# A change to a kernel

A Trainium2 kernel in raw Bass. Each change is traced through the code before it is run; then its result is given, and at the end why.

## The inputs

From the reference program:

~~~python
kernel_name = 'mk_adj_ffn_d1_adj_r2_2343b5'
~~~

The reference program's inputs, by name, type and shape:

~~~text
x: float32 [2048, 512]
adj: float32 [2048, 2048]
L0_gnn_W: float32 [8, 512, 64]
L0_gnn_a1: float32 [8, 64]
L0_gnn_a2: float32 [8, 64]
L0_gnn_W1: float32 [256, 512]
L0_gnn_b1: float32 [256]
L0_gnn_W2: float32 [128, 256]
L0_gnn_b2: float32 [128]
L0_gnn_W3: float32 [256, 128]
L0_gnn_b3: float32 [256]
L0_gnn_W4: float32 [512, 256]
L0_gnn_b4: float32 [512]
L0_ffn_gate_W: float32 [512, 8]
L0_ffn_gate_b: float32 [8]
L0_ffn_expert_W: float32 [8, 512, 512]
L0_ffn_expert_b: float32 [8, 512]
~~~

## The kernel

This version passes the check below. Parts that the changes do not touch are left out, as marked.

~~~python
from contextlib import ExitStack
import concourse.bass as bass
from concourse import mybir
ALU = mybir.AluOpType
ACT = mybir.ActivationFunctionType
AX = mybir.AxisListType
F32 = mybir.dt.float32
F32R = mybir.dt.float32r
BF16 = mybir.dt.bfloat16
RMAX = bass.bass_isa.ReduceOp.max
P = 128
N = 2048
F = 512
H = 8
D = 64
DX = D + 1
NT = N // P
KF = F // P
CH = 512
NC = N // CH
TC = CH // P
E = 8
# ... lines 23 to 26 left out
ALPHA = 0.2
LN_EPS = 1e-5
GATE_EPS = 1e-4
W_THRES = 0.1
TOPK = 2
NS = (TOPK * N + E * (P - 1)) // P
XR = 3
STEEP = float(2 ** 64)
def layer_kernel(nc, x, adj_t, w, a1, a2, w1, b1, w2, b2, w3, b3, w4, b4,
                 gate_w, gate_b, expert_w, expert_b, ident, head_pick, before, route, prefix, out):
    with ExitStack() as whole:
        def sb(stack, name, shape, dt=F32, side=None):
            return stack.enter_context(nc.sbuf_tensor(name, shape, dt, side=side))
        def ps(stack, name, shape, dt=F32):
# ... lines 41 to 47 stand in the diff
        xn2_d = nc.dram_tensor("xn2_d", (N, F), F32).ap()
        y_d = nc.dram_tensor("y_d", (NS * P, F), F32).ap()
        adj_tiles = adj_t.rearrange("(t p) i -> p t i", p=P)
        sums_kept = ExitStack()
        num = sb(sums_kept, "num", [P, NT, H, DX], side="right")
        colsum = sb(sums_kept, "colsum", [P, H, DX], side="right")
        attention = ExitStack()
        scale = sb(attention, "scale", [P, NT, H, 2])
        adj_bf = sb(attention, "adj_bf", [P, 2, NT, CH], BF16)
        steep_d = sb(attention, "steep_d", [P, NT, H])
        s_rows3 = sb(attention, "s_rows3", [96, N], BF16)
        pick = sb(attention, "pick", [96, H + 1, P], BF16)
        adj_in = sb(attention, "adj_in", [P, 2, CH])
        rows = adj_bf[0:2 * H, 1].rearrange("p t i -> p (t i)").bitcast(F32)[:, 0:N]
        with ExitStack() as st:
            xs = sb(st, "xs", [P, NT, F])
            xt_hi = sb(st, "xt_hi", [P, 2, KF, CH], F32R)
            xt_lo = sb(st, "xt_lo", [P, 2, KF, CH], F32R)
            xn = sb(st, "xn", [P, TC, F])
            adj_in2 = sb(st, "adj_in2", [P, 2, CH])
            w_raw = sb(st, "w_raw", [P, KF, F])
# ... lines 69 to 90 stand in the diff
            wh_done, wh_out, rows_done, rows_out = sem("wh_done"), sem("wh_out"), sem("rows_done"), sem("rows_out")
            ones_done = sem("ones_done")
# ... lines 93 to 107 stand in the diff
                        sp.dma_start((adj_in, adj_in2)[j % 2][:], adj_tiles[:, j * 2:(j + 1) * 2, 0:CH]).then_inc(a0_in[j % 2], 16)
                @block.gpsimd
                def _(pool):
                    pool.memset(half[:], -0.5).then_inc(half_done, 1)
                    pool.memset(eps[:], LN_EPS).then_inc(half_done, 1)
# ... lines 113 to 185 stand in the diff
                    def turn(k):
                        for u in range(TC):
                            pe.wait_ge(xn_done, k * TC + u + 1)
                            for f in range(KF):
                                mm = pe.transpose(p_x[:, f, u * P:(u + 1) * P],
# ... lines 191 to 224 stand in the diff
            dmax = sb(st, "dmax", [P, H])
            dtop = sb(st, "dtop", [P, H])
            ex = sb(st, "ex", [P, 2, NT, H])
            q = sb(st, "q", [P, NT, H])
# ... lines 229 to 256 stand in the diff
                    for t in range(NT):
                        mm = pe.transpose(p_sd[:, t, :], rows[:, t * P:(t + 1) * P], id_sb[0:2 * H, 0:2 * H])
                    mm.then_inc(sd_done, 1)
                    pe.wait_ge(ones_s, 1)
                    for t in range(NT):
                        mm = pe.matmul(p_cs[:], ones[:], num[:, t, :, 0:D], start=(t == 0), stop=(t == NT - 1))
                    mm.then_inc(cs_done, 1)
# ... lines 264 to 270 stand in the diff
                    dve.tensor_reduce(dmax[:], sd[:, :, H:2 * H].rearrange("p t h -> p h t"), AX.X, ALU.max).then_inc(dmax_done, 1)
                    dve.tensor_scalar(steep_d[:], sd[:, :, H:2 * H], STEEP, None, ALU.mult).then_inc(m_step, 1)
                    dve.wait_ge(dtop_done, 1)
                    top = dtop[:].rearrange("p (a h) -> p a h", a=1).broadcast_to([P, NT, H])
                    dve.tensor_tensor(ex[:, 0], sd[:, :, H:2 * H], top, ALU.subtract).then_inc(arg_done, 1)
                    dve.tensor_tensor(q[:], sd[:, :, 0:H], top, ALU.add).then_inc(m_step, 1)
                    dve.wait_ge(m_step, 2)
                    dve.scalar_tensor_tensor(m[:], q[:], ALPHA, q[:], ALU.mult, ALU.max).then_inc(m_step, 1)
# ... lines 279 to 304 stand in the diff
                def _(pool):
# ... lines 306 to 340 stand in the diff
            m1 = sb(st, "m1", [P, NG, JG, CH], BF16)
            m0 = sb(st, "m0", [P, RB, JG, CH], BF16)
            sums = sb(st, "sums", [P, 2, TC, 2, DX])
            fill = sb(st, "fill", [P, CH], BF16)
            empty = sb(st, "empty", [P, TC])
            mean = sb(st, "mean", [P, TC, DX])
            p_acc = ps(st, "p_acc", [P, TC, CH])
            p_s = ps(st, "p_s", [P, 2, CH])
            adj_in_s, conv_done = sem("adj_in_s"), sem("conv_done")
            s_ready, relu_done, m1_ready, m1_used, m0_ready = (
                sem("s_ready"), sem("relu_done"), sem("m1_ready"), sem("m1_used"), sem("m0_ready"))
            tiles_done, acc_read, sums_used, scaled, fill_s = (
                sem("tiles_done"), sem("acc_read"), sem("sums_used"), sem("scaled"), sem("fill_s"))
            DXX = 2 * PARTS * DX
            def heads(eng, body):
                with eng.Fori(0, NC // 2) as cc:
                    for cb in range(2):
                        with eng.Fori(0, H // 2) as hh:
                            for hb in range(2):
                                body((cc * 2 + cb) * H + hh * 2 + hb, cc * 2 + cb, hh * 2 + hb, hb, cb)
            with nc.Block() as block:
                @block.sync
                def _(sp):
                    for c in range(1, NC):
                        with sp.Fori(0, NT // 2) as j:
                            sp.wait_ge(conv_done, (c - 1) * (NT // 2) + 1 + j)
                            sp.dma_start(adj_in[:], adj_tiles[:, bass.ds(j * 2, 2), c * CH:(c + 1) * CH]).then_inc(adj_in_s, 16)
                @block.gpsimd
                def _(pool):
                    pool.sem_inc(conv_done, 1)
                    pool.sem_inc(sums_used, 3)
                    def scale_head(n, c, h, hb):
                        pool.wait_ge(acc_read, TC * n + 2 * TC)
                        pool.tensor_tensor(sums[:, hb], sums[:, hb],
                                           scale[:, c * TC:(c + 1) * TC, h, :].unsqueeze(3).broadcast_to([P, TC, 2, DX]),
                                           ALU.mult).then_inc(scaled, 1)
                        mine = num[:, c * TC:(c + 1) * TC, h, :]
                        pool.wait_ge(scaled, 4 * n + 1)
                        pool.tensor_tensor(mine, sums[:, hb, :, 0, :], sums[:, hb, :, 1, :], ALU.add).then_inc(sums_used, 1)
                        pool.wait_ge(sums_used, n + 4)
                        pool.tensor_scalar(empty[:], num[:, c * TC:(c + 1) * TC, h, D], 0.0, None, ALU.is_equal).then_inc(scaled, 1)
                        pool.wait_ge(scaled, 4 * n + 2)
                        pool.tensor_tensor(mean[:], colsum[:, h:h + 1, :].broadcast_to([P, TC, DX]),
                                           empty[:].unsqueeze(2).broadcast_to([P, TC, DX]), ALU.mult).then_inc(scaled, 1)
                        pool.wait_ge(scaled, 4 * n + 3)
                        pool.tensor_tensor(mine, mine, mean[:], ALU.add).then_inc(scaled, 1)
                    for c in range(NC):
                        if c >= 1 and c < NC - 1:
                            pool.wait_ge(m0_ready, c * H * NG + NG)
                        for h in range(H):
                            if c < NC - 1:
# ... lines 392 to 396 left out
                def _(act):
                    act.sem_inc(relu_done, 2 * NG * JG)
                    def body(n, c, h, hb, cb):
                        act.wait_ge(s_ready, n + 1)
                        for g in range(NG):
                            act.wait_ge(m1_used, n * NG + g + 1)
                            act.wait_ge(m0_ready, n * NG + g + 1)
                            for j in range(JG):
                                t = g * JG + j
                                act.activation(m1[:, g, j, :], p_s[:, hb, :], ACT.Relu, scale=STEEP,
                                               bias=steep_d[:, t, bass.ds(h, 1)]).then_inc(relu_done, 1)
                    heads(act, body)
                @block.vector
                def _(dve):
                    dve.sem_inc(m0_ready, NG)
                    dve.memset(fill[:], 0.0).then_inc(fill_s, 1)
                    def evacuate(n, hb):
                        dve.wait_ge(sums_used, n + 1)
                        for i in range(TC):
                            dve.wait_ge(tiles_done, n * HT + TC + i + 1)
                            dve.tensor_reduce(sums[:, 1 - hb, i], p_acc[:, i, 0:DXX].rearrange("p (m k d) -> p m d k", m=2, k=PARTS),
                                              AX.X, ALU.add).then_inc(acc_read, 1)
                    def body(n, c, h, hb, cb):
                        dve.wait_ge(conv_done, c * (NT // 2) + 1)
                        for g in range(NG):
                            edges = adj_bf[:, cb, g * JG:(g + 1) * JG, :]
                            dve.wait_ge(relu_done, (n * NG + g) * JG + (2 * NG + 1) * JG)
                            dve.tensor_tensor(m1[:, g], m1[:, g], edges, ALU.min).then_inc(m1_ready, 1)
                            dve.wait_ge(tiles_done, (n * NG + g) * TC + TC)
                            dve.wait_ge(m1_ready, n * NG + g + 1)
                            dve.tensor_tensor(m0[:, g % RB], edges, m1[:, g], ALU.subtract).then_inc(m0_ready, 1)
                            if g == 0:
                                evacuate(n, hb)
                    heads(dve, body)
                    evacuate(NC * H, 0)
                @block.tensor
# ... lines 433 to 442 stand in the diff
                                pe.wait_ge(relu_done, n * NG * JG + 2 * NG * JG)
                                pe.matmul(p_s[:, 1 - hb, :], pick[:, bass.ds(h + 1, 1), :].rearrange("p a c -> p (a c)"),
                                          s_rows3[:, bass.ds(c * CH, CH)], start=True, stop=True).then_inc(s_ready, 1)
                            pe.wait_ge(m1_ready, n * NG + g + 1)
                            for i in range(TC):
                                if g == 0:
                                    pe.wait_ge(acc_read, n * TC + i + 1)
                                for j in range(JG):
                                    mm = pe.matmul(p_acc[:, i, 0:DXX // 2], m1[:, g, j, i * P:(i + 1) * P],
                                                   uv[:, g * JG + j, bass.ds(h, 1), 0].rearrange("p a k d -> p (a k d)"),
                                                   start=(g == 0 and j == 0), stop=False, skip_group_check=True)
                            mm.then_inc(m1_used, 1)
                            pe.wait_ge(m0_ready, n * NG + g + 1 + NG)
                            for i in range(TC):
                                for j in range(JG):
                                    mm = pe.matmul(p_acc[:, i, DXX // 2:DXX], m0[:, g % RB, j, i * P:(i + 1) * P],
                                                   uv[:, g * JG + j, bass.ds(h, 1), 1].rearrange("p a k d -> p (a k d)"),
                                                   start=False, stop=(g == NG - 1 and j == JG - 1), skip_group_check=True)
                                mm.then_inc(tiles_done, 1)
# ... lines 462 to 464 left out
        x2 = sb(late, "x2", [P, NT, F])
# ... lines 466 to 471 left out
        ew_raw = sb(raw_kept, "ew_raw", [P, E, KF, F])
        ew_in, small_in, xn2_out = sem("ew_in"), sem("small_in"), sem("xn2_out")
        with ExitStack() as st:
            layers = [("w1", w1, F, F1), ("w2", w2, F1, F2), ("w3", w3, F2, F3), ("w4", w4, F3, F), ("gate", gate_w, F, E)]
# ... lines 476 to 479 left out
            b4_sb = sb(st, "b4_sb", [P, F])
            h_sb = sb(st, "h_sb", [P, TC, F])
            e_sb = sb(st, "e_sb", [P, TC, F])
            et_hi = sb(st, "et_hi", [P, KF, CH], F32R)
            et_lo = sb(st, "et_lo", [P, KF, CH], F32R)
            y_f = sb(st, "y_f", [P, 2, CH])
            y_hi = sb(st, "y_hi", [P, 2, CH], F32R)
            y_lo = sb(st, "y_lo", [P, 2, CH], F32R)
            rden = sb(st, "rden", [P, TC, H])
            stats = sb(st, "stats2", [P, TC, 6])
            mv = sb(st, "mv2", [P, TC, 2])
            rstd = sb(st, "rstd2", [P, TC])
            half = sb(st, "half2", [P, TC])
            eps = sb(st, "eps2", [P, TC])
            p_t = ps(st, "p_t", [P, KF, CH])
            p_m = ps(st, "p_m", [P, 4, CH])
            raw_in = [sem(f"raw_in{i}") for i in range(5)]
            b_in, raw_hi, raw_lo = sem("b_in"), sem("raw_hi"), sem("raw_lo")
            xb_in = [sem(f"xb_in{c}") for c in range(NC)]
            half_s, h_step, exp_s = sem("half_s"), sem("h_step"), sem("exp_s")
            turned, e_hi, e_lo = sem("turned"), sem("e_hi"), sem("e_lo")
            mm_done, y_act, y_cut = sem("mm_done"), sem("y_act"), sem("y_cut")
            xb_s, x2_s, stat_s, mean_s, var_s, rstd_s = (
                sem("xb_s"), sem("x2_s"), sem("stat_s"), sem("mean_s"), sem("var_s"), sem("rstd_s"))
            xn2_s, turned2, n_hi, n_lo, g_done, g_out = (
                sem("xn2_s"), sem("turned2"), sem("n_hi"), sem("n_lo"), sem("g_done"), sem("g_out"))
# ... lines 506 to 510 left out
            def spare(c):
                return num[:, c * TC:(c + 1) * TC].rearrange("p t h d -> p (t h d)")[:, 0:TC * F].rearrange("p (t f) -> p t f", f=F)
            def steps(stage_parts):
                for k in range(NC + 2):
                    for lag, part in stage_parts:
                        if 0 <= k - lag < NC:
                            part(k - lag)
            with nc.Block() as block:
                @block.sync
                def _(sp):
                    for i, (name, src, k, m_) in enumerate(layers):
# ... lines 522 to 528 left out
                    def load(c):
                        sp.wait_ge(h_step, c * 5 + 2)
                        sp.dma_start(spare(c), x_tiles[:, c * TC:(c + 1) * TC, :]).then_inc(xb_in[c], 16)
                        for e in range(c * E // NC, (c + 1) * E // NC):
                            sp.dma_start(ew_raw[:, e], expert_w[e].rearrange("(k p) f -> p k f", p=P)).then_inc(ew_in, 16)
# ... lines 534 to 536 left out
                    steps([(0, load), (2, store_norm)])
                @block.gpsimd
                def _(pool):
                    pool.memset(half[:], -0.5).then_inc(half_s, 1)
                    pool.memset(eps[:], LN_EPS).then_inc(half_s, 1)
                    pool.wait_ge(b_in, 64)
                    pool.wait_ge(half_s, 2)
                    def residual(c):
                        pool.wait_ge(xb_in[c], 16)
                        pool.tensor_tensor(spare(c), spare(c), b4_sb[:].unsqueeze(1).broadcast_to([P, TC, F]), ALU.add).then_inc(xb_s, 1)
                    def deviation(c):
                        pool.wait_ge(mean_s, TC * (c + 1))
                        pool.tensor_tensor(rstd[:], mv[:, :, 1], eps[:], ALU.add).then_inc(var_s, 1)
                        pool.wait_ge(var_s, c + 1)
                        pool.tensor_tensor(rstd[:], rstd[:], half[:], ALU.pow).then_inc(rstd_s, 1)
                    steps([(0, residual), (1, deviation)])
                @block.vector
                def _(dve):
                    for i, (name, src, k, m_) in enumerate(layers):
                        dve.wait_ge(raw_hi, i + 1)
                        dve.tensor_tensor(cut[name][1][:], raw[name], cut[name][0][:].bitcast(F32), ALU.subtract).then_inc(raw_lo, 1)
                    def heads_out(c):
                        mine = num[:, c * TC:(c + 1) * TC]
                        dve.reciprocal(rden[:], mine[:, :, :, D]).then_inc(h_step, 1)
# ... lines 561 to 563 left out
                        dve.tensor_tensor(h_sb[:].rearrange("p t (h d) -> p t h d", h=H), mine[:, :, :, 0:D],
                                          rden[:].unsqueeze(3).broadcast_to([P, TC, H, D]), ALU.mult).then_inc(h_step, 1)
                        dve.wait_ge(h_step, c * 5 + 2)
                        dve.tensor_scalar(e_sb[:], h_sb[:], 0.0, None, ALU.min).then_inc(h_step, 1)
                    def elu(c):
                        dve.wait_ge(exp_s, c + 1)
                        dve.scalar_tensor_tensor(h_sb[:], h_sb[:], 0.0, e_sb[:], ALU.max, ALU.add).then_inc(h_step, 1)
                        dve.wait_ge(h_step, c * 5 + 4)
                        dve.tensor_scalar(h_sb[:], h_sb[:], -1.0, None, ALU.add).then_inc(h_step, 1)
                    def enc_lo(c):
                        for f in range(KF):
                            dve.wait_ge(e_hi, c * KF + f + 1)
                            dve.tensor_tensor(et_lo[:, f, :], p_t[:, f, :], et_hi[:, f, :].bitcast(F32), ALU.subtract).then_inc(e_lo, 1)
                    def hidden_lo(c, first, slots):
                        for n, slot in enumerate(slots, first):
                            dve.wait_ge(y_act, c * 10 + 2 * n + 2)
                            dve.tensor_tensor(y_lo[:, slot, :], y_f[:, slot, :], y_hi[:, slot, :].bitcast(F32), ALU.subtract).then_inc(y_cut, 1)
                    def layer_out(c):
                        dve.wait_ge(xb_s, c + 1)
                        for i in range(TC):
                            dve.wait_ge(mm_done, c * 9 + 6 + i)
                            dve.tensor_tensor(x2[:, c * TC + i, :], p_m[:, i, :], spare(c)[:, i, :], ALU.add).then_inc(x2_s, 1)
                        for i in range(TC):
                            dve.wait_ge(x2_s, c * TC + i + 1)
                            dve.bn_stats(stats[:, i, :], x2[:, c * TC + i, :]).then_inc(stat_s, 1)
                        for i in range(TC):
                            dve.wait_ge(stat_s, c * TC + i + 1)
                            dve.bn_aggr(mv[:, i, :], stats[:, i, :]).then_inc(mean_s, 1)
# ... lines 592 to 635 left out
                def _(pe):
                    pe.wait_ge(raw_lo, len(layers))
                    def product(dst, name, o, k, hi, lo):
                        w_h, w_l = cut[name]
                        for n, (l, r) in enumerate([(w_h, hi), (w_l, hi), (w_h, lo)]):
                            for f in range(k):
                                mm = pe.matmul(dst, l[:, f, o * P:(o + 1) * P], r[:, f, :], start=(n + f == 0), stop=(n == 2 and f == k - 1))
                        return mm
                    def turn(src, done):
                        for f in range(KF):
                            for i in range(TC):
                                mm = pe.transpose(p_t[:, f, i * P:(i + 1) * P], src[:, i, f * P:(f + 1) * P], id_sb[:])
                            mm.then_inc(done, 1)
# ... lines 649 to 668 left out
                    def layer4(c):
# ... lines 670 to 673 left out
                        for i in range(TC):
                            for n, (l, r) in enumerate([(y_hi, w_h), (y_hi, w_l), (y_lo, w_h)]):
                                for f in range(2):
                                    mm = pe.matmul(p_m[:, i, :], l[:, f, i * P:(i + 1) * P], r[:, f, :],
# ... lines 678 to 684 left out
                    def gate(c):
                        pe.wait_ge(n_lo, (c + 1) * KF)
                        w_h, w_l = cut["gate"]
                        for i in range(TC):
                            for n, (l, r) in enumerate([(et_hi, w_h), (et_hi, w_l), (et_lo, w_h)]):
                                for f in range(KF):
                                    mm = pe.matmul(p_m[:, 3, i * E:(i + 1) * E], l[:, f, i * P:(i + 1) * P], r[:, f, :],
# ... lines 692 to 696 left out
        with ExitStack() as st:
            ew_lo = sb(st, "ew_lo", [P, E, KF, F], F32R)
            ew_hi = sb(st, "ew_hi", [P, E, KF, F], F32R)
            xt_hi = sb(st, "xt_hi2", [P, XR, F], F32R)
            xt_lo = sb(st, "xt_lo2", [P, XR, F], F32R)
# ... lines 702 to 754 left out
            with nc.Block() as block:
# ... lines 756 to 790 left out
                def _(act):
                    act.wait_ge(ew_in, 16 * E)
                    def cut_hi(e):
                        act.activation(ew_hi[:, e], ew_raw[:, e], ACT.Copy).then_inc(ewhi_s, 1)
# ... lines 795 to 808 left out
                def _(dve):
# ... lines 810 to 814 left out
                    def cut_lo(e):
                        dve.wait_ge(ewhi_s, e + 1)
                        dve.tensor_tensor(ew_lo[:, e], ew_raw[:, e], ew_hi[:, e].bitcast(F32), ALU.subtract).then_inc(ewlo_s, 1)
# ... lines 818 to 891 left out
                    def lo(s, r):
# ... lines 893 to 913 left out
                def _(pe):
# ... lines 915 to 918 left out
                    for t in range(NT):
                        mm = pe.matmul(counts[:, t + 1:, :], prefix_sb[:, 1, :], sel_bf[:, t:t + 1, :].broadcast_to([P, NT - t, E]),
# ... lines 921 to 924 left out
                    for i in range(2 * NT):
                        mm = pe.matmul(p_r[:, 256:256 + 2 * NS], one_r[:, i, :], one_q[:, i].rearrange("p a s -> p (a s)"),
                                       start=(i == 0), stop=(i == 2 * NT - 1))
                    mm.then_inc(node_done, 1)
                    def turn(k, r):
                        pe.wait_ge(xg_in[r], k * 16 + 16)
                        for f in range(KF):
                            mm = pe.transpose(p_t[:, r, f * P:(f + 1) * P], xg[:, r, f * P:(f + 1) * P], id_sb[:])
                        mm.then_inc(turned3, 1)
                    def body(s, k, r, last):
# ... lines 935 to 939 left out
                        for f in range(KF):
                            hi, lo = xt_hi[:, r, f * P:(f + 1) * P], xt_lo[:, r, f * P:(f + 1) * P]
# ... lines 942 to 944 left out
                            mm = pe.matmul(p_y[:, r, :], lo, w_h, start=False, stop=(f == KF - 1))
# ... lines 946 to 991 left out
~~~

## The check

Each version is built for the chip and then run in the instruction-level simulator with its race detector on. The run must end, and the outputs must be finite and agree with the reference within bounds. A version can fail by a data race, a semaphore race, a deadlock, NaN or inf, wrong values, a read of memory that it has not written, or a refusal by the build. The simulator fills memory that was never written with NaN and refuses most reads of bytes that still belong to an earlier tile. The race detector takes semaphore waits and drains, with what follows from them, as order. Queue order serves between TensorE's matmuls and transposes, except in the row-tile case below; on another engine it does not order a compute instruction's write after an earlier compute instruction's read, whatever the distance. It also counts as data races, when nothing orders them, two engines on one PSUM bank and 32-partition quadrant, reads included; two matmuls from different row tiles of one tiling mode into one bank and quadrant; and two Pool instructions in which different Q7 cores both read or both write the same 16 partitions, the cores being counted from each operand's start partition. A wait on an engine's compute instruction covers its earlier compute instructions. Most reads of SBUF or PSUM bytes last written under another tensor's name are refused, padding included.

## Change 1, to the kernel above

~~~diff
--- before.py
+++ after.py
@@ -41,7 +41,6 @@
             return stack.enter_context(nc.psum_tensor(name, shape, dt))
         def sem(name):
             return whole.enter_context(nc.semaphore(name))
-        carried = sem("carried")
         id_sb = sb(whole, "id_sb", [P, P])
         x_tiles = x.rearrange("(t p) f -> p t f", p=P)
         out_tiles = out.rearrange("(t p) f -> p t f", p=P)
@@ -69,22 +68,26 @@
             w_hi = sb(st, "w_hi", [P, KF, F], F32R)
             w_lo = sb(st, "w_lo", [P, KF, F], F32R)
             a_in = sb(st, "a_in", [P, 2, F])
-            wa_prod = sb(st, "wa_prod", [P, KF, F])
+            wa_prod = sb(st, "wa_prod", [P, 2, KF, F])
             wa = sb(st, "wa", [P, KF, 2 * H])
             wa_hi = sb(st, "wa_hi", [P, KF, 2 * H], F32R)
             wa_lo = sb(st, "wa_lo", [P, KF, 2 * H], F32R)
-            stats = sb(st, "stats", [P, TC, 6])
-            mv = sb(st, "mv", [P, TC, 2])
-            rstd = sb(st, "rstd", [P, TC])
+            stats = sb(st, "stats", [P, NT, 6])
+            mv = sb(st, "mv", [P, NT, 2])
+            rstd = sb(st, "rstd", [P, NT])
             half = sb(st, "half", [P, TC])
             eps = sb(st, "eps", [P, TC])
+            rest = sb(st, "rest", [H, CH])
+            part2 = sb(st, "part2", [H, CH], BF16)
             p_x = ps(st, "p_x", [P, KF, CH])
             p_wh = ps(st, "p_wh", [P, 2, F])
             p_rows = ps(st, "p_rows", [2 * H, CH])
             id_in, w_in, a_in_s = sem("id_in"), sem("w_in"), sem("a_in_s")
-            x_in = [sem("x_in0"), sem("x_in1")]
+            x_in = [sem(f"x_in{k}") for k in range(NC)]
+            stat_done, zero_s, p1_s, rest_s, p2_s = sem("stat_done"), sem("zero_s"), sem("p1_s"), sem("rest_s"), sem("p2_s")
             a0_in, a0_read = [sem("a0_in0"), sem("a0_in1")], sem("a0_read")
             whi_done, wlo_done, wa_step, wa_cut = sem("whi_done"), sem("wlo_done"), sem("wa_step"), sem("wa_cut")
+            wa_sum = sem("wa_sum")
             half_done, var_done, mean_done, rstd_done, xn_done = (
                 sem("half_done"), sem("var_done"), sem("mean_done"), sem("rstd_done"), sem("xn_done"))
             xt_done, xhi_done, xlo_done = sem("xt_done"), sem("xhi_done"), sem("xlo_done")
@@ -93,15 +96,15 @@
             with nc.Block() as block:
                 @block.sync
                 def _(sp):
-                    for g in range(2):
-                        sp.dma_start(xs[:, g * TC:(g + 1) * TC, :], x_tiles[:, g * TC:(g + 1) * TC, :]).then_inc(x_in[g], 16)
+                    def load(k):
+                        sp.dma_start(xs[:, k * TC:(k + 1) * TC, :], x_tiles[:, k * TC:(k + 1) * TC, :]).then_inc(x_in[k], 16)
+                    load(0)
+                    sp.dma_start(w_raw[:], w.rearrange("(k p) c -> p k c", p=P)).then_inc(w_in, 16)
                     sp.dma_start(id_sb[:], ident).then_inc(id_in, 16)
-                    sp.dma_start(w_raw[:], w.rearrange("(k p) c -> p k c", p=P)).then_inc(w_in, 16)
                     sp.dma_start(a_in[:, 0, :], a1.partition_broadcast(P)).then_inc(a_in_s, 16)
                     sp.dma_start(a_in[:, 1, :], a2.partition_broadcast(P)).then_inc(a_in_s, 16)
-                    for g in range(2, NC):
-                        sp.wait_ge(x_in[g % 2], 16)
-                        sp.dma_start(xs[:, g * TC:(g + 1) * TC, :], x_tiles[:, g * TC:(g + 1) * TC, :]).then_inc(x_in[g % 2], 16)
+                    for k in range(1, NC):
+                        load(k)
                     for j in range(NT // 2):
                         if j >= 2:
                             sp.wait_ge(a0_read, j - 1)
@@ -113,73 +116,118 @@
                     pool.memset(num[:, :, :, D:DX], 1.0).then_inc(ones_done, 1)
                     pool.memset(colsum[:, :, D:DX], float(N)).then_inc(ones_done, 1)
                     pool.wait_ge(half_done, 2)
-                    def group(k):
+                    def deviation(k):
+                        mine = rstd[:, k * TC:(k + 1) * TC]
                         pool.wait_ge(mean_done, TC * (k + 1))
-                        pool.tensor_tensor(rstd[:], mv[:, :, 1], eps[:], ALU.add).then_inc(var_done, 1)
+                        pool.tensor_tensor(mine, mv[:, k * TC:(k + 1) * TC, 1], eps[:], ALU.add).then_inc(var_done, 1)
                         pool.wait_ge(var_done, k + 1)
-                        pool.tensor_tensor(rstd[:], rstd[:], half[:], ALU.pow).then_inc(rstd_done, 1)
-                    with pool.Fori(0, NC) as k:
-                        group(k)
+                        pool.tensor_tensor(mine, mine, half[:], ALU.pow).then_inc(rstd_done, 1)
+                    deviation(0)
+                    pool.wait_ge(w_in, 16)
+                    pool.wait_ge(a_in_s, 32)
+                    for i in range(2):
+                        pool.tensor_tensor(wa_prod[:, i], w_raw[:], a_in[:, i:i + 1, :].broadcast_to([P, KF, F]), ALU.mult).then_inc(wa_step, 1)
+                        if i == 0:
+                            deviation(1)
+                    for k in range(2, NC):
+                        deviation(k)
                     for j in range(NT // 2):
                         pool.wait_ge(a0_in[j % 2], 16 * (j // 2 + 1))
                         pool.tensor_scalar(adj_bf[:, 0, j * 2:(j + 1) * 2, :], (adj_in, adj_in2)[j % 2][:], 0.0, None, ALU.is_gt).then_inc(a0_read, 1)
                 @block.vector
                 def _(dve):
-                    def group(gg, b):
-                        k = gg * 2 + b
-                        dve.wait_ge(x_in[b], 16 * (gg + 1))
-                        dve.sem_inc(carried, 1)
+                    def statistics(k):
+                        dve.wait_ge(x_in[k], 16)
+                        tiles = range(k * TC, (k + 1) * TC)
+                        for t in tiles:
+                            dve.bn_stats(stats[:, t, :], xs[:, t, :]).then_inc(stat_done, 1)
+                        for t in tiles:
+                            dve.wait_ge(stat_done, t + 1)
+                            dve.bn_aggr(mv[:, t, :], stats[:, t, :]).then_inc(mean_done, 1)
+                    def normalise(k):
+                        dve.wait_ge(rstd_done, k + 1)
+                        if k:
+                            dve.wait_ge(xt_done, k * KF)
                         for u in range(TC):
-                            dve.bn_stats(stats[:, u, :], xs[:, bass.ds(k * TC + u, 1), :].rearrange("p a f -> p (a f)")).then_inc(wa_step, 1)
-                        for u in range(TC):
-                            dve.wait_ge(wa_step, k * TC + u + 5)
-                            dve.sem_inc(carried, 1)
-                            dve.bn_aggr(mv[:, u, :], stats[:, u, :]).then_inc(mean_done, 1)
-                        dve.wait_ge(rstd_done, k + 1)
-                        for u in range(TC):
-                            xv = xs[:, bass.ds(k * TC + u, 1), :].rearrange("p a f -> p (a f)")
-                            dve.tensor_scalar(xn[:, u, :], xv, mv[:, u, 0:1], rstd[:, u:u + 1], ALU.subtract, ALU.mult).then_inc(xn_done, 1)
+                            t = k * TC + u
+                            dve.tensor_scalar(xn[:, u, :], xs[:, t, :], mv[:, t, 0:1], rstd[:, t:t + 1], ALU.subtract, ALU.mult).then_inc(xn_done, 1)
+                    def cut_lo(k):
                         for f in range(KF):
                             dve.wait_ge(xhi_done, k * KF + f + 1)
-                            dve.tensor_tensor(xt_lo[:, b, f, :], p_x[:, f, :], xt_hi[:, b, f, :].bitcast(F32),
+                            dve.tensor_tensor(xt_lo[:, k % 2, f, :], p_x[:, f, :], xt_hi[:, k % 2, f, :].bitcast(F32),
                                               ALU.subtract).then_inc(xlo_done, 1)
-                    dve.wait_ge(w_in, 16)
-                    dve.wait_ge(a_in_s, 32)
-                    for i in range(2):
-                        if i:
-                            dve.wait_ge(wa_step, 2)
-                        dve.tensor_tensor(wa_prod[:], w_raw[:], a_in[:, i:i + 1, :].broadcast_to([P, KF, F]),
-                                          ALU.mult).then_inc(wa_step, 1)
-                        dve.wait_ge(wa_step, 2 * i + 1)
-                        dve.tensor_reduce(wa[:, :, i * H:(i + 1) * H], wa_prod[:].rearrange("p k (h d) -> p k h d", h=H),
-                                          AX.X, ALU.add).then_inc(wa_step, 1)
+                    def logit_weight(i):
+                        dve.wait_ge(wa_step, i + 1)
+                        dve.tensor_reduce(wa[:, :, i * H:(i + 1) * H], wa_prod[:, i].rearrange("p k (h d) -> p k h d", h=H),
+                                          AX.X, ALU.add).then_inc(wa_sum, 1)
+                    def cut_rows(k):
+                        here = slice(k * CH, (k + 1) * CH)
+                        dve.wait_ge(p1_s, k + 1)
+                        dve.tensor_tensor(rest[:], rows[0:H, here], s_rows3[0:H, here], ALU.subtract).then_inc(rest_s, 1)
+                        dve.wait_ge(rest_s, 4 * k + 1)
+                        if k:
+                            dve.wait_ge(p2_s, k)
+                        dve.tensor_copy(part2[:], rest[:]).then_inc(rest_s, 1)
+                        dve.wait_ge(rest_s, 4 * k + 2)
+                        dve.tensor_tensor(rest[:], rest[:], part2[:], ALU.subtract).then_inc(rest_s, 1)
+                        dve.wait_ge(rest_s, 4 * k + 3)
+                        dve.tensor_copy(s_rows3[64:64 + H, here], rest[:]).then_inc(rest_s, 1)
+                    dve.memzero(s_rows3[:].bitcast(mybir.dt.uint32)).then_inc(zero_s, 1)
+                    statistics(0)
+                    normalise(0)
                     dve.wait_ge(whi_done, 1)
                     dve.tensor_tensor(w_lo[:], w_raw[:], w_hi[:].bitcast(F32), ALU.subtract).then_inc(wlo_done, 1)
-                    dve.wait_ge(wa_step, 4)
+                    cut_lo(0)
+                    statistics(1)
+                    logit_weight(0)
+                    normalise(1)
+                    logit_weight(1)
+                    dve.wait_ge(wa_sum, 2)
                     dve.tensor_copy(wa_hi[:], wa[:]).then_inc(wa_cut, 1)
                     dve.wait_ge(wa_cut, 1)
                     dve.tensor_tensor(wa_lo[:], wa[:], wa_hi[:].bitcast(F32), ALU.subtract).then_inc(wa_cut, 1)
-                    with dve.Fori(0, NC // 2) as gg:
-                        for b in range(2):
-                            group(gg, b)
+                    statistics(2)
+                    for k in range(1, NC):
+                        cut_lo(k)
+                        if k + 1 < NC:
+                            normalise(k + 1)
+                        if k + 2 < NC:
+                            statistics(k + 2)
+                        cut_rows(k - 1)
+                    cut_rows(NC - 1)
                 @block.scalar
                 def _(act):
                     act.wait_ge(w_in, 16)
                     act.activation(w_hi[:], w_raw[:], ACT.Copy).then_inc(whi_done, 1)
-                    def group(gg, b):
-                        k = gg * 2 + b
+                    def cut_hi(k):
                         for f in range(KF):
                             act.wait_ge(xt_done, k * KF + f + 1)
-                            act.activation(xt_hi[:, b, f, :], p_x[:, f, :], ACT.Copy).then_inc(xhi_done, 1)
+                            act.activation(xt_hi[:, k % 2, f, :], p_x[:, f, :], ACT.Copy).then_inc(xhi_done, 1)
+                    def wh_copy(k, tiles):
+                        for u in tiles:
+                            t = k * TC + u
+                            act.wait_ge(wh_done, t + 1)
+                            act.activation(num[:, t, :, 0:D], p_wh[:, u % 2, :].rearrange("p (h d) -> p h d", h=H), ACT.Copy).then_inc(wh_out, 1)
+                    def rows_copy(k):
+                        here = slice(k * CH, (k + 1) * CH)
                         act.wait_ge(rows_done, k + 1)
-                        act.activation(rows[:, bass.ds(k * CH, CH)], p_rows[:], ACT.Copy).then_inc(rows_out, 1)
-                        for u in range(TC):
-                            act.wait_ge(wh_done, k * TC + u + 1)
-                            act.activation(num[:, bass.ds(k * TC + u, 1), :, 0:D].rearrange("p a h d -> p (a h) d"),
-                                           p_wh[:, u % 2, :].rearrange("p (h d) -> p h d", h=H), ACT.Copy).then_inc(wh_out, 1)
-                    with act.Fori(0, NC // 2) as gg:
-                        for b in range(2):
-                            group(gg, b)
+                        act.activation(rows[:, here], p_rows[:], ACT.Copy).then_inc(rows_out, 1)
+                        act.wait_ge(rows_out, k + 1)
+                        act.activation(s_rows3[0:H, here], rows[0:H, here], ACT.Copy).then_inc(p1_s, 1)
+                    def second_part(k):
+                        act.wait_ge(rest_s, 4 * k + 2)
+                        act.activation(s_rows3[32:32 + H, k * CH:(k + 1) * CH], part2[:], ACT.Copy).then_inc(p2_s, 1)
+                    cut_hi(0)
+                    act.wait_ge(zero_s, 1)
+                    for k in range(NC):
+                        wh_copy(k, (0, 1))
+                        if k + 1 < NC:
+                            cut_hi(k + 1)
+                        wh_copy(k, (2, 3))
+                        if k:
+                            second_part(k - 1)
+                        rows_copy(k)
+                    second_part(NC - 1)
                 @block.tensor
                 def _(pe):
                     pe.wait_ge(id_in, 16)
@@ -191,34 +239,34 @@
                                                   xn[:, u, f * P:(f + 1) * P], id_sb[:])
                                 if u == TC - 1:
                                     mm.then_inc(xt_done, 1)
-                    def products(k, b, first):
-                        pe.wait_ge(xlo_done, (k + 1) * KF)
-                        if not first:
-                            pe.wait_ge(rows_out, k)
-                        for n, (l, r) in enumerate([(wa_hi, xt_hi), (wa_hi, xt_lo), (wa_lo, xt_hi)]):
-                            for f in range(KF):
-                                mm = pe.matmul(p_rows[:], l[:, f, :], r[:, b, f, :], start=(n + f == 0), stop=(n == 2 and f == KF - 1))
-                        mm.then_inc(rows_done, 1)
-                        for u in range(TC):
-                            if not (first and u < 2):
+                    def wh(k, tiles):
+                        for u in tiles:
+                            if k * TC + u >= 2:
                                 pe.wait_ge(wh_out, k * TC + u - 1)
                             for f in range(KF):
-                                hi, lo = (t[:, b, f, u * P:(u + 1) * P] for t in (xt_hi, xt_lo))
+                                hi, lo = (t[:, k % 2, f, u * P:(u + 1) * P] for t in (xt_hi, xt_lo))
                                 pe.matmul(p_wh[:, u % 2, :], hi, w_hi[:, f, :], start=(f == 0), stop=False)
                                 pe.matmul(p_wh[:, u % 2, :], hi, w_lo[:, f, :], start=False, stop=False)
                                 mm = pe.matmul(p_wh[:, u % 2, :], lo, w_hi[:, f, :], start=False, stop=(f == KF - 1))
                             mm.then_inc(wh_done, 1)
+                    def logits(k):
+                        if k:
+                            pe.wait_ge(rows_out, k)
+                        for n, (l, r) in enumerate([(wa_hi, xt_hi), (wa_hi, xt_lo), (wa_lo, xt_hi)]):
+                            for f in range(KF):
+                                mm = pe.matmul(p_rows[:], l[:, f, :], r[:, k % 2, f, :], start=(n + f == 0), stop=(n == 2 and f == KF - 1))
+                        mm.then_inc(rows_done, 1)
                     turn(0)
                     pe.wait_ge(wlo_done, 1)
-                    pe.wait_ge(wa_cut, 2)
-                    products(0, 0, True)
-                    pe.wait_ge(xlo_done, KF)
-                    turn(1)
-                    products(1, 1, False)
-                    with pe.Fori(1, NC // 2) as gg:
-                        for b in range(2):
-                            turn(gg * 2 + b)
-                            products(gg * 2 + b, b, False)
+                    for k in range(NC):
+                        pe.wait_ge(xlo_done, (k + 1) * KF)
+                        wh(k, (0, 1))
+                        if k + 1 < NC:
+                            turn(k + 1)
+                        wh(k, (2, 3))
+                        if k == 0:
+                            pe.wait_ge(wa_cut, 2)
+                        logits(k)
         uv = sb(attention, "uv", [P, NT, H, 2, PARTS, DX], BF16)
         with ExitStack() as st:
             sd = sb(st, "sd", [P, NT, 2 * H])
@@ -229,28 +277,33 @@
             m = sb(st, "m", [P, NT, H])
             arg = sb(st, "arg", [P, NT, H, 2])
             ones = sb(st, "ones", [P, P])
-            part2 = sb(st, "part2", [H, N], BF16)
             pick_in = sb(st, "pick_in", [96, (H + 1) * P])
-            wgt = sb(st, "wgt", [P, 2, 2, H, DX])
+            wgt = sb(st, "wgt", [P, 2, 2, 2, H, DX])
             p_sd = ps(st, "p_sd", [P, NT, 2 * H])
             p_cs = ps(st, "p_cs", [P, F])
             sd_done, sd_out, dmax_done, dtop_done = sem("sd_done"), sem("sd_out"), sem("dmax_done"), sem("dtop_done")
             arg_done, m_step, ex_done, scale_done = sem("arg_done"), sem("m_step"), sem("ex_done"), sem("scale_done")
-            rest_s, p1_s, p2_s, zero_s, pick_s, pickb_s = (sem("rest_s"), sem("p1_s"), sem("p2_s"), sem("zero_s"),
-                                                          sem("pick_s"), sem("pickb_s"))
+            pick_s, pickb_s = sem("pick_s"), sem("pickb_s")
             shift_s = sem("shift_s")
             ones_s, cs_done, cs_out = sem("ones_s"), sem("cs_done"), sem("cs_out")
             wgt_done, cut1, rest1, cut2, cut3 = sem("wgt_done"), sem("cut1"), sem("rest1"), sem("cut2"), sem("cut3")
+            def part(t, s, i):
+                return uv[:, bass.ds(t, 1), :, s, i, :].rearrange("p a h d -> p (a h) d")
+            def skewed(eng, ahead_of, behind):
+                ahead_of(0, 0)
+                with eng.Fori(0, NT // 2 - 1) as tt:
+                    for b in range(2):
+                        ahead_of(tt * 2 + b + 1, 1 - b)
+                        behind(tt * 2 + b, b)
+                ahead_of(NT - 1, 1)
+                behind(NT - 2, 0)
+                behind(NT - 1, 1)
             with nc.Block() as block:
                 @block.sync
                 def _(sp):
                     sp.dma_start(pick_in[:], head_pick).then_inc(pick_s, 16)
-                    sp.wait_ge(p1_s, 1)
-                    sp.dma_start(s_rows3[H:H + 1, 0:N - CH], s_rows3[0:1, CH:N]).then_inc(shift_s, 16)
-                    sp.wait_ge(p2_s, 1)
-                    sp.dma_start(s_rows3[32 + H:33 + H, 0:N - CH], s_rows3[32:33, CH:N]).then_inc(shift_s, 16)
-                    sp.wait_ge(rest_s, 4)
-                    sp.dma_start(s_rows3[64 + H:65 + H, 0:N - CH], s_rows3[64:65, CH:N]).then_inc(shift_s, 16)
+                    for q in range(0, 96, 32):
+                        sp.dma_start(s_rows3[q + H:q + H + 1, 0:N - CH], s_rows3[q:q + 1, CH:N]).then_inc(shift_s, 16)
                     sp.wait_ge(shift_s, 48)
                 @block.tensor
                 def _(pe):
@@ -264,7 +317,6 @@
                 @block.vector
                 def _(dve):
                     dve.memset(ones[:], 1.0).then_inc(ones_s, 1)
-                    dve.memzero(s_rows3[:].bitcast(mybir.dt.uint32)).then_inc(zero_s, 1)
                     dve.wait_ge(sd_done, 1)
                     dve.tensor_copy(sd[:], p_sd[:]).then_inc(sd_out, 1)
                     dve.wait_ge(sd_out, 1)
@@ -279,26 +331,18 @@
                     dve.wait_ge(m_step, 3)
                     dve.tensor_tensor(arg[:, :, :, 0], q[:], m[:], ALU.subtract).then_inc(m_step, 1)
                     dve.scalar_tensor_tensor(arg[:, :, :, 1], q[:], ALPHA, m[:], ALU.mult, ALU.subtract).then_inc(m_step, 1)
-                    dve.sem_inc(rest1, 2)
-                    dve.sem_inc(cut3, 2)
-                    with dve.Fori(0, NT) as t:
+                    dve.sem_inc(rest1, 4)
+                    dve.sem_inc(cut3, 4)
+                    def rest_of(t, b):
                         for s in range(2):
                             dve.wait_ge(cut1, 2 * t + s + 1)
                             dve.wait_ge(cut3, 2 * t + s + 1)
-                            first = uv[:, bass.ds(t, 1), :, s, 0, :].rearrange("p a h d -> p (a h) d")
-                            dve.tensor_tensor(wgt[:, 1, s], wgt[:, 0, s], first, ALU.subtract).then_inc(rest1, 1)
+                            dve.tensor_tensor(wgt[:, b, 1, s], wgt[:, b, 0, s], part(t, s, 0), ALU.subtract).then_inc(rest1, 1)
+                    def third_of(t, b):
                         for s in range(2):
                             dve.wait_ge(cut2, 2 * t + s + 1)
-                            second, third = (uv[:, bass.ds(t, 1), :, s, i, :].rearrange("p a h d -> p (a h) d") for i in (1, 2))
-                            dve.tensor_tensor(third, wgt[:, 1, s], second, ALU.subtract).then_inc(cut3, 1)
-                    dve.wait_ge(p1_s, 1)
-                    dve.tensor_tensor(rows[0:H, :], rows[0:H, :], s_rows3[0:H, :], ALU.subtract).then_inc(rest_s, 1)
-                    dve.wait_ge(rest_s, 1)
-                    dve.tensor_copy(part2[:], rows[0:H, :]).then_inc(rest_s, 1)
-                    dve.wait_ge(rest_s, 2)
-                    dve.tensor_tensor(rows[0:H, :], rows[0:H, :], part2[:], ALU.subtract).then_inc(rest_s, 1)
-                    dve.wait_ge(rest_s, 3)
-                    dve.tensor_copy(s_rows3[64:64 + H, :], rows[0:H, :]).then_inc(rest_s, 1)
+                            dve.tensor_tensor(part(t, s, 2), wgt[:, b, 1, s], part(t, s, 1), ALU.subtract).then_inc(cut3, 1)
+                    skewed(dve, rest_of, third_of)
                     dve.wait_ge(cs_done, 1)
                     dve.tensor_copy(colsum[:, :, 0:D], p_cs[:].rearrange("p (h d) -> p h d", h=H)).then_inc(cs_out, 1)
                 @block.gpsimd
@@ -306,35 +350,33 @@
                     pool.wait_ge(dmax_done, 1)
                     pool.partition_all_reduce(dtop[:], dmax[:], P, RMAX).then_inc(dtop_done, 1)
                     pool.wait_ge(ex_done, 2)
-                    with pool.Fori(0, NT) as t:
-                        for s in range(2):
-                            pool.wait_ge(rest1, 2 * t + s + 1)
-                            pool.tensor_tensor(wgt[:, 0, s], num[:, bass.ds(t, 1), :, :].rearrange("p a h d -> p (a h) d"),
-                                               ex[:, s, bass.ds(t, 1), :].rearrange("p a h -> p (a h)").unsqueeze(2).broadcast_to([P, H, DX]),
-                                               ALU.mult).then_inc(wgt_done, 1)
+                    with pool.Fori(0, NT // 2) as tt:
+                        for b in range(2):
+                            for s in range(2):
+                                t = tt * 2 + b
+                                pool.wait_ge(rest1, 2 * t + s + 1)
+                                pool.tensor_tensor(wgt[:, b, 0, s], num[:, bass.ds(t, 1), :, :].rearrange("p a h d -> p (a h) d"),
+                                                   ex[:, s, bass.ds(t, 1), :].rearrange("p a h -> p (a h)").unsqueeze(2).broadcast_to([P, H, DX]),
+                                                   ALU.mult).then_inc(wgt_done, 1)
                 @block.scalar
                 def _(act):
-                    act.wait_ge(zero_s, 1)
-                    act.activation(s_rows3[0:H, :], rows[0:H, :], ACT.Copy).then_inc(p1_s, 1)
                     act.wait_ge(arg_done, 1)
                     act.activation(ex[:, 1], ex[:, 0], ACT.Exp, scale=ALPHA).then_inc(ex_done, 1)
                     act.wait_ge(ex_done, 1)
                     act.activation(ex[:, 0], ex[:, 0], ACT.Exp).then_inc(ex_done, 1)
                     act.wait_ge(m_step, 5)
                     act.activation(scale[:], arg[:], ACT.Exp).then_inc(scale_done, 1)
-                    with act.Fori(0, NT) as t:
+                    def first_of(t, b):
                         for s in range(2):
                             act.wait_ge(wgt_done, 2 * t + s + 1)
-                            act.activation(uv[:, bass.ds(t, 1), :, s, 0, :].rearrange("p a h d -> p (a h) d"),
-                                           wgt[:, 0, s], ACT.Copy).then_inc(cut1, 1)
+                            act.activation(part(t, s, 0), wgt[:, b, 0, s], ACT.Copy).then_inc(cut1, 1)
+                    def second_of(t, b):
                         for s in range(2):
-                            act.wait_ge(rest1, 2 * t + s + 3)
-                            act.activation(uv[:, bass.ds(t, 1), :, s, 1, :].rearrange("p a h d -> p (a h) d"),
-                                           wgt[:, 1, s], ACT.Copy).then_inc(cut2, 1)
+                            act.wait_ge(rest1, 2 * t + s + 5)
+                            act.activation(part(t, s, 1), wgt[:, b, 1, s], ACT.Copy).then_inc(cut2, 1)
+                    skewed(act, first_of, second_of)
                     act.wait_ge(pick_s, 16)
                     act.activation(pick[:], pick_in[:].rearrange("p (h c) -> p h c", h=H), ACT.Copy).then_inc(pickb_s, 1)
-                    act.wait_ge(rest_s, 2)
-                    act.activation(s_rows3[32:32 + H, :], part2[:], ACT.Copy).then_inc(p2_s, 1)
         RB = 2
         HT = NG * TC
         with ExitStack() as st:
@@ -433,10 +475,10 @@
                 def _(pe):
                     pe.sem_inc(m1_used, NG)
                     pe.sem_inc(tiles_done, TC)
+                    pe.matmul(p_s[:, 0, :], pick[:, 0, :], s_rows3[:, 0:CH], start=True, stop=True).then_inc(s_ready, 1)
                     pe.wait_ge(fill_s, 1)
                     for i in range(TC):
                         pe.matmul(p_acc[:, i, :], fill[:, 0:P], fill[:], start=True, stop=True).then_inc(tiles_done, 1)
-                    pe.matmul(p_s[:, 0, :], pick[:, 0, :], s_rows3[:, 0:CH], start=True, stop=True).then_inc(s_ready, 1)
                     def body(n, c, h, hb, cb):
                         for g in range(NG):
                             if g == 1:
~~~

### Trace

1. The diff, in order.
 - `carried` is removed.
 - Projection buffers: `wa_prod` doubles; `stats`, `mv`, `rstd` grow to NT; `rest` [8,512] F32 and `part2` [8,512] BF16 are new. `x_in` becomes four semaphores; `stat_done`, `zero_s`, `p1_s`, `rest_s`, `p2_s`, `wa_sum` are new here.
 - sync: loads reordered, no waits between x loads.
 - gpsimd: per-k `rstd`/`mv` slices, plus the `wa_prod` multiply.
 - vector: statistics, normalise, cut_lo, logit_weight, cut_rows, all unrolled.
 - scalar: cut_hi, wh_copy, rows_copy, second_part.
 - tensor: wh, turn, logits interleaved.
 - Second block: `wgt` doubles, a skewed uv pipeline, shift DMAs without waits, row cutting removed.
 - Third block: the first `p_s` matmul moves before the `fill` matmuls.

2. Space in the first scope, bytes per partition. xs 32768, xt pair 32768, xn 8192, adj_in2 4096, w_raw/w_hi/w_lo 24576, a_in 4096, wa_prod 16384, wa trio 768, stats 384, mv 128, rstd 64, half and eps 32, rest 2048, part2 1024: 127328. Attention: 1024+32768+512+4096+2304+4096 = 44800. num and colsum 35360, id_sb 512. Total 208000, against about 208 KiB = 212992 usable by the Trainium skill's SBUF page. It fits, with about 4,800 to spare. Second scope, with three parts: uv 99840, wgt 16640, small ones 9280, kept 80672, total 206432. It fits as well. PSUM in the first scope: p_x 4 banks, p_wh 2, p_rows 1.

3. Can the loads or Pool go wrong? Each x_in[k] gets one DMA and is waited at 16. `deviation(k)` waits `mean_done` 4(k+1); the slices are disjoint, and the in-place pow waits `var_done` k+1. Pool writes `wa_prod[:, i]` after w_in 16 and a_in_s 32; DVE reads it after `wa_step` i+1. The two halves are distinct, so no reuse exists. Closed.

4. Does `p_x`, `xn` or `xt` reuse hold? `turn(k+1)` follows `xlo_done` (k+1)*4, and each cut_lo follows its xhi, so both readers of p_x are done. `normalise(k)` waits `xt_done` 4k before overwriting xn. `cut_hi(2)` overwrites slot 0 after `wh_done` 6 (u=1 of k=1), and that PE instruction comes after `logits(0)`, the last reader of slot 0. cut_lo(2) inherits this through xhi_done. Closed.

5. Does the first block run to its end? PE: turn(0), wh(0,01), turn(1), wh(0,23), logits(0). DVE reaches `wa_cut` 2 after normalise(1), whose xt_done 4 comes from turn(0). ACT runs cut_hi(0), wh_copy(0,01), cut_hi(1), wh_copy(0,23), rows_copy(0), giving p1_s=1. DVE at k=1 does cut_lo(1), normalise(2) (xt_done 8), statistics(3), cut_rows(0), which needs that p1_s. ACT at k=1 reaches second_part(0), needing rest_s 2, which cut_rows(0) gives. At k=3 cut_rows(2) needs p1_s 3 and cut_rows(3) needs p1_s 4; the latter follows second_part(2) at rest_s 10, inside cut_rows(2). No cycle.

6. Is s_rows3 sound? `memzero` gives zero_s; ACT waits it before its first write, so `p1_s` carries the order to DVE's write of rows 64:72 as well. Rows 8, 40 and 72 are zeroed before the shift DMAs. DVE reads rows[0:8] after p1_s, which follows rows_out. Both SBUF inputs start in quadrant 0. Closed.

7. Is `part2` reused safely? In cut_rows(k), ACT's earlier read is covered by `p2_s` k. DVE's earlier read is instruction 4(k-1)+3 on rest_s, and the wait for rest_s 4k+1 comes before the new write. Closed.

8. Is `rest` reused safely? The last reader in cut_rows(k) is `dve.tensor_copy(s_rows3[64:64 + H, here], rest[:])`, which raises rest_s to 4k+4. The next writer is `dve.tensor_tensor(rest[:], rows[0:H, here], s_rows3[0:H, here], ALU.subtract)` in cut_rows(k+1), behind only `dve.wait_ge(p1_s, k + 1)` with its own k. The wait `rest_s, 4 * k + 1` stands after that write. So does some other wait carry rest_s 4 to DVE before cut_rows(1)?

9. DVE between them: cut_lo(2) waits xhi_done 9..12; normalise(3) waits rstd_done 4 and xt_done 12; cut_rows(1) waits p1_s 2. xhi_done 12 comes from cut_hi(2), after turn(2), which needs xn_done 12 from normalise(2): before cut_rows(0) in DVE order. rstd_done 4 rests on statistics(3), also earlier than cut_rows(0). p1_s 2 comes from rows_copy(1). On ACT this follows second_part(0), which waited `rest_s, 4 * k + 2` = 2, not 4. On PE it follows logits(1), with xlo_done 8 from cut_lo(1), again before cut_rows(0). The highest DVE instruction covered is therefore rest_s 2; the copy at 4 is uncovered.

10. The other pairs. cut_rows(1) to (2): p1_s 3 follows second_part(1), rest_s 6, while the reader is at 8; logits(2) rests on turn(3), xn_done 16, and xlo_done 12, both before cut_rows(1). cut_rows(2) to (3) are adjacent: p1_s 4 carries rest_s 10, while the reader is at 12; xlo_done 16 is before cut_rows(2). The same gap each time. The check says that queue order on an engine other than TensorE does not order a write after an earlier read. The pipeline flush does not supply it either: the Trainium skill's Vector page says the DRAIN is no data-visibility fence. No explicit drain is printed in this stretch.

11. Second block. Pool writes `wgt[:, b, 0, s]` for tile t after rest1 2t+s+1; with 4 preset, that is tile t-2's rest_of, which itself waited cut1. DVE writes `wgt[:, b, 1, s]` after cut3 2t+s+1, tile t-2's third_of, which waited cut2. ACT's second_of waits 2t+s+5, the matching increment. At t=15, s=1 this is 36 = 4+32, reached. DVE runs rest_of(t+1) before third_of(t), using the other b. Closed.

12. Third block: the `p_s` matmul reads pick and s_rows3 from before the block and writes bank p_s[:,0], apart from p_acc. Its s_ready increment is still the first. Nothing new there.

13. Ranking: the one fault is the write of `rest` at the head of cut_rows(1) against the copy that reads it at the end of cut_rows(0). It lacks an ordering wait on every schedule, and no earlier build or hang fault was found. The numbers would probably be right in queue order, but the race detector should report two unordered accesses to SBUF. The forecast is a data race on `rest`.

Verdict before the run: it fails with a data race (chance of passing: 5 in 100).

### Result

The version failed with a data race.

~~~text
RaceCondition: Single-core race (core 0)
WRITE(rest) without proper synchronization with prior op READ(rest) which is DVE instruction #62, but this WRITE is only synchronized with DVE instructions through #61.
Prior Instruction I-222 : DVE TensorCopy wait:S[rest_s]>=3 out=[dt.bfloat16@s_rows3_set+131072:[[2048, 8], [1, 512]]] in=[dt.float32@rest_set:[[512, 8], [1, 512]]]  update:S[rest_s]++1
Current Instruction I-238 : DVE TensorTensor wait:S[p1_s]>=2 out=[dt.float32@rest_set:[[512, 8], [1, 512]]] in=[dt.float32@adj_bf_set+4608:[[8192, 8], [1, 512]], dt.bfloat16@s_rows3_set+512:[[2048, 8], [1, 512]]] op=AluOpType.subtract  update:S[rest_s]++1
~~~

## Trying a fix

Steps 8 to 10 found it: I-222, DVE #62, is the copy raising rest_s to 4; I-238 heads cut_rows(1). Coverage through #61 comes from DVE's own wait for rest_s 3, so step 9's 2 is one low. Repair: wait for rest_s 4k first, each later k included.

~~~diff
--- before.py
+++ after.py
@@ -164,4 +164,6 @@
                         here = slice(k * CH, (k + 1) * CH)
                         dve.wait_ge(p1_s, k + 1)
+                        if k:
+                            dve.wait_ge(rest_s, 4 * k)
                         dve.tensor_tensor(rest[:], rows[0:H, here], s_rows3[0:H, here], ALU.subtract).then_inc(rest_s, 1)
                         dve.wait_ge(rest_s, 4 * k + 1)
~~~

Each call of cut_rows raises rest_s four times, so 4k is reached exactly when the last copy of call k-1 has finished, and the increment to 4k+1 stands behind the wait. Only earlier DVE instructions feed it, so no cycle arises, and no buffer grows. The guard leaves k = 0 unchanged. The remaining risk is a fault later in the run, in the skewed uv pipeline or the third block, which the first report hid; recounting their waits showed none. Chance of passing: 88 in 100.

The patched version passed the check.

The pass confirms that the wait for `rest_s` 4k closes the race and that no second fault was hidden behind it; the patched version was not run on a chip. The patch cures the fault and adds no order beyond the last reader of each earlier call. It keeps the rest of the change. The printed code shows no other place to mend.

## Why change 1 failed

The deciding rule comes from the check's text: on an engine other than TensorE, queue order does not order a write after an earlier read. Before the change the row cutting ran once, in place in `rows`, so no later call rewrote a scratch tile.

On a chip only the checker objects, by the Trainium skill's Vector page model: I-222's output starts at partition 64 (quadrant 2). The next DVE instruction, `cut_lo(2)` writing `xt_lo`, starts in quadrant 0, so it is held until the copy has finished, and I-238 comes later still. This is a model, and was not run on a chip.

The trace in hindsight. Step 8 named the pair and step 9 decided it, showing that no wait covers the final copy. One number in step 9 is false: "The highest DVE instruction covered is therefore rest_s 2". The true count is 3, by the copy's own wait. Step 10 counts only what `p1_s` carries, 6 and 10; DVE's own waits already cover 7 and 11, with the readers at 8 and 12, so the gap remains there too. The space sums of step 2 recount to 208000 and 206432, the second assuming three parts, since `PARTS` is in left-out lines. The patched version settles, in the simulator, the doubts about deadlock, `part2` and `wgt`.

To carry over. When a scratch tile is rewritten on an engine other than TensorE, check that the waits or drains before the rewrite, with what follows from them, cover every earlier read of it, counting the engine's own waits as well as those carried by other engines.
